# A change to a kernel

A Trainium2 kernel in Tile for eight cores. Each change is traced through the code before it is run; then its result is given, and at the end why.

## The inputs

From the reference program:

~~~python
kernel_name = 'mk_seq_preln_d2_jaxref_r8_4c7b14'
~~~

The reference program's inputs, by name, type and shape, before any split over the cores:

~~~text
L0_attn_z: bfloat16 [4, 1024, 128]
L0_attn_W_qkv: bfloat16 [384, 128]
L0_ffn_w_gate: bfloat16 [352, 128]
L0_ffn_w_up: bfloat16 [352, 128]
L0_ffn_w_down: bfloat16 [128, 352]
L1_attn_w_qkv: bfloat16 [384, 128]
L1_attn_w_out: bfloat16 [128, 128]
L1_attn_b_out: bfloat16 [128]
L1_ffn_router_w: bfloat16 [128, 8]
L1_ffn_w1: bfloat16 [8, 128, 512]
L1_ffn_w2: bfloat16 [8, 512, 128]
L1_ffn_bias: bfloat16 [1, 1, 128]
~~~

## The kernel

This version passes the check below. Parts that the changes do not touch are left out, as marked.

~~~python
import ml_dtypes
import numpy as np
import concourse.bass as bass
import concourse.tile as tile
from concourse import mybir
F32 = mybir.dt.float32
BF = mybir.dt.bfloat16
I32 = mybir.dt.int32
U32 = mybir.dt.uint32
AF = mybir.ActivationFunctionType
OP = mybir.AluOpType
AX = mybir.AxisListType
NPBF = ml_dtypes.bfloat16
SCALE = float(1.0 / np.sqrt(np.float32(8.0)))
EPS = 1e-5
SAFE = 76.0
GROUPS = [list(range(8))]
def input_shard_spec():
    return {"L0_attn_z": (("core_a", "core_b"), None, None)}
def _consts():
    ident = np.eye(128, dtype=np.float32)
    padp = np.zeros((128, 4, 144), np.float32)
# ... lines 23 to 27 left out
    e8 = np.zeros((128, 32), np.float32)
# ... lines 29 to 33 left out
    jmask = np.zeros((128, 2), np.float32)
# ... lines 35 to 39 left out
    io8 = np.tile(np.arange(8, dtype=np.float32)[None], (128, 1))
# ... lines 41 to 60 left out
def _masks():
    k = np.arange(128)[:, None]
    q = np.arange(128)[None]
    big = np.float32(-3e38)
    out = np.zeros((2, 128, 2, 128), np.float32)
    for par in range(2):
        out[par, :, 0] = np.where(k <= q, 0, big)
        out[par, :, 1] = np.where(k < q, 0, big) if par == 0 else np.where(k <= q, 0, big)
    return out.astype(NPBF)
# ... lines 70 to 74 left out
    one = np.ones((128, 128), np.float32)
# ... lines 76 to 87 left out
def kernel(tc: tile.TileContext, ins: dict, outs: list) -> None:
    nc = tc.nc
    PE, DVE, ACT, POOL, SP = nc.tensor, nc.vector, nc.scalar, nc.gpsimd, nc.sync
# ... lines 91 to 99 left out
    with ExitStack() as es:
        cp = es.enter_context(tc.tile_pool(name="cp", bufs=1))
        wk = es.enter_context(tc.tile_pool(name="wk", bufs=2))
        ep = es.enter_context(tc.tile_pool(name="ep", bufs=6))
        pp = es.enter_context(tc.tile_pool(name="pp", bufs=1, space=bass.MemoryType.PSUM))
        def ps_sc(name):
            return pp.tile([128, 2, 512], F32, tag="sc", bufs=3, name=name)
        def ps_av(name):
            return pp.tile([128, 512], F32, tag="av", bufs=1, name=name)
        def ps_ms(name):
            return pp.tile([128, 512], F32, tag="ms", bufs=1, name=name)
        ACT.preload_act_table_set("exp_and_others")
        z = ins["L0_attn_z"]
        x_all = cp.tile([128, 4, 2, 128], BF, name="x_all")
        zv = z[0].rearrange("(n p r) d -> r p n d", p=128, r=2)
        ident = cp.tile([128, 128], BF, name="ident")
        big = cp.tile([128, big_np.shape[1]], BF, name="big")
        small = cp.tile([128, small_np.shape[1]], F32, name="small")
        w0 = cp.tile([128, 3, 128], BF, name="w0")
# ... lines 119 to 125 left out
        ident = ident[:]
        padp = big[:, 0:576].rearrange("p (g c) -> p g c", g=4)
        e8 = big[:, 576:608]
# ... lines 129 to 131 left out
        jmask = small[:, 9:11]
# ... lines 133 to 141 left out
        wq_p = cp.tile([128, 4, 128], BF, name="wq_p")
        wk_p = cp.tile([128, 4, 128], BF, name="wk_p")
        mhalf = cp.tile([128, 4], F32, name="mhalf")
        e_t = cp.tile([128, 16], F32, name="e_t")
        vp0 = cp.tile([128, 2, 4, 16, 32], BF, tag="vp0", name="vp0")
        negm = cp.tile([128, 4, 512], BF, name="negm")
        def ln_stats(blocks):
            nb = len(blocks)
            st = wk.tile([128, nb, 6], F32, tag=f"st{nb}", name="st")
            mv = wk.tile([128, nb, 2], F32, tag=f"mv{nb}", name="mv")
            rs = wk.tile([128, 2, nb], F32, tag=f"rs{nb}", name="rs")
            for i, b in enumerate(blocks):
                DVE.bn_stats(out=st[:, i, :], in_=b)
            for i in range(nb):
                DVE.bn_aggr(out=mv[:, i, :], in_=st[:, i, :])
            POOL.tensor_scalar(out=rs[:, 0, :], in0=mv[:, :, 1], scalar1=EPS, scalar2=None, op0=OP.add)
            POOL.tensor_tensor(out=rs[:, 1, :], in0=rs[:, 0, :], in1=mhalf[:, 0:nb], op=OP.pow)
            return mv, rs
        def ln_apply(o, x, mv, rs, i):
            DVE.tensor_scalar(
                out=o, in0=x, scalar1=mv[:, i, 0:1], scalar2=rs[:, 1, i : i + 1], op0=OP.subtract, op1=OP.mult
            )
        last_q = [None]
        def fp4_steps(x, o, cols, tag, eng=DVE, eng2=None):
            eng2 = eng2 or eng
            nbk = cols // 16
            am = wk.tile([128, 2, nbk], F32, tag=tag + "am", name="am")
            s, inv = am[:, 0, :], am[:, 1, :]
            xb = x.rearrange("p (b k) -> p b k", k=16)
            DVE.tensor_reduce(out=s, in_=xb, axis=AX.X, op=OP.max, apply_absolute_value=True)
            DVE.tensor_scalar(out=s, in0=s, scalar1=1.0 / 6.0, scalar2=1e-12, op0=OP.mult, op1=OP.max)
            DVE.reciprocal(out=inv, in_=s)
            DVE.tensor_scalar(out=inv, in0=inv, scalar1=1.0 - 2.0**-22, scalar2=None, op0=OP.mult)
            v = wk.tile([128, cols], F32, tag=tag + "v", name="fv")
            m = wk.tile([128, cols], F32, tag=tag + "m", name="fm")
            vb = v[:].rearrange("p (b k) -> p b k", k=16)
            eng.tensor_tensor(out=vb, in0=xb, in1=inv.unsqueeze(2).to_broadcast([128, nbk, 16]), op=OP.mult)
            yield
            DVE.tensor_scalar(
                out=m[:].bitcast(I32), in0=v[:].bitcast(I32), scalar1=0x7F800000, scalar2=None, op0=OP.bitwise_and
            )
            DVE.tensor_scalar(out=m[:], in0=m[:], scalar1=1.0, scalar2=1.5 * 2.0**22, op0=OP.max, op1=OP.mult)
            eng.tensor_tensor(out=v[:], in0=v[:], in1=m[:], op=OP.add)
            eng2.tensor_tensor(out=v[:], in0=v[:], in1=m[:], op=OP.subtract)
            last_q[0] = eng2.tensor_tensor(
                out=o.rearrange("p (b k) -> p b k", k=16),
                in0=vb,
                in1=s.unsqueeze(2).to_broadcast([128, nbk, 16]),
                op=OP.mult,
            )
        def fp4(*a):
            for _ in fp4_steps(*a):
                pass
        z0 = cp.tile([128, 2, 4, 128], BF, name="z0")
        zT = cp.tile([128, 2, 512], BF, name="zT")
        zTo = cp.tile([128, 512], BF, name="zTo")
        k0 = [cp.tile([128, 2, 512], BF, tag=f"k_{g}", name=f"k0_{g}") for g in range(4)]
        q0 = [cp.tile([128, 2, 512], BF, tag=f"q_{g}", name=f"q0_{g}") for g in range(4)]
        wq_c = cp.tile([128, 128], BF, name="wq_c")
        wk_c = cp.tile([128, 128], BF, name="wk_c")
        wv_c = cp.tile([128, 128], BF, name="wv_c")
        def fill_w0():
            w0t = ps_ms("w0t")
            for c in range(3):
                PE.matmul(w0t[:, c * 128 : (c + 1) * 128], lhsT=w0[:, c, :], rhs=ident, start=True, stop=True)
            wc_v = w0t[:, 0:384].rearrange("p (h w d) -> p w h d", w=3, d=8)
            wp_v = w0t[:, 0:384].rearrange("p (j g w d) -> p w g j d", j=4, g=4, w=3)
            h8 = lambda t: t[:].rearrange("p (h d) -> p h d", d=8)
            p8 = lambda t: t[:].rearrange("p g (j r) -> p g j r", j=4)[:, :, :, 0:8]
            for g in range(4):
                ACT.copy(out=p8(wk_p)[:, g], in_=wp_v[:, 1, g])
                ACT.copy(out=p8(wq_p)[:, g], in_=wp_v[:, 0, g])
            ACT.copy(out=h8(wv_c), in_=wc_v[:, 2])
            ACT.copy(out=h8(wq_c), in_=wc_v[:, 0])
            ACT.copy(out=h8(wk_c), in_=wc_v[:, 1])
        def q_proj(gs, lo, hi, shift, alloc=ps_ms, first=False):
            qp = alloc("qp")
            w = hi - lo
            for i, g in enumerate(gs):
                PE.matmul(
                    qp[:, i * w : (i + 1) * w],
                    lhsT=wq_p[:, g, :],
                    rhs=zT[:, bass.ds(par_pe, 1), lo:hi] if first else zTo[:, lo:hi],
                    start=True,
                    stop=not shift,
                )
                if shift:
                    PE.matmul(
                        qp[:, i * w : (i + 1) * w], lhsT=ident, rhs=negm[:, g, lo:hi], start=False, stop=True
                    )
            for i, g in enumerate(gs):
                for jp in range(2):
                    DVE.tensor_scalar(
                        out=q0[g][:, jp, lo:hi],
                        in0=qp[:, i * w : (i + 1) * w],
                        scalar1=jmask[:, jp : jp + 1],
                        scalar2=None,
                        op0=OP.mult,
                    )
        def q_late():
            qp = ps_sc("qp")
            for g in range(1, 4):
                o = qp[:, g // 3, (g % 2 == 0) * 256 : (g % 2 == 0) * 256 + 256]
                PE.matmul(o, lhsT=wq_p[:, g, :], rhs=zTo[:, 256:512], start=True, stop=False)
                PE.matmul(o, lhsT=ident, rhs=negm[:, g, 256:512], start=False, stop=True)
            for g in range(1, 4):
                o = qp[:, g // 3, (g % 2 == 0) * 256 : (g % 2 == 0) * 256 + 256]
                for jp in range(2):
                    DVE.tensor_scalar(
                        out=q0[g][:, jp, 256:512], in0=o, scalar1=jmask[:, jp : jp + 1], scalar2=None, op0=OP.mult
                    )
        def k_proj(g, h, eng):
            lo, hi = h * 256, (h + 1) * 256
            kp = ps_ms("kp")
            for r in range(2):
                PE.matmul(
                    kp[:, r * 256 : (r + 1) * 256], lhsT=wk_p[:, g, :], rhs=zT[:, r, lo:hi], start=True, stop=True
                )
            kv = kp[:].rearrange("p (r c) -> p r c", r=2)
            if eng is ACT:
                ACT.activation(out=k0[g][:, :, lo:hi], in_=kv, func=AF.Identity, bias=onescol)
            else:
                return DVE.tensor_scalar(out=k0[g][:, :, lo:hi], in0=kv, scalar1=onescol, scalar2=None, op0=OP.add)
# ... lines 265 to 281 left out
        peak = cp.tile([128, 1], BF, name="peak")
        row = cp.tile([1, 96], F32, name="row")
        flagi = cp.tile([1, 1], I32, name="flagi")
        sqs = [None] * 3
        def score_squares(i):
            b = ps_ms("bk")
            if i < 2:
                PE.matmul(b[:], lhsT=wk_c[:], rhs=zT[:, i, :], start=True, stop=True)
            else:
                PE.matmul(b[:], lhsT=wq_c[:], rhs=zTo[:], start=True, stop=True)
            sqs[i] = wk.tile([128, 512], BF, tag="sq", bufs=3, name="sq")
            DVE.tensor_copy(out=sqs[i][:], in_=b[:])
            return POOL.tensor_tensor(out=sqs[i][:], in0=sqs[i][:], in1=sqs[i][:], op=OP.mult)
        def score_norms():
            nk = ps_ms("nk")
            for i in range(3):
                PE.matmul(
# ... lines 299 to 302 left out
                    stop=True,
                    tile_position=(0, 32 * i),
                    skip_group_check=True,
                )
            for i in range(3):
                DVE.tensor_reduce(
                    out=peak[32 * i : 32 * i + 16, :], in_=nk[32 * i : 32 * i + 16, :], axis=AX.X, op=OP.max
                )
        def score_flag():
            bs = ps_ms("bs")
            PE.matmul(bs[0:1, 0:128], lhsT=peak[:], rhs=ident, start=True, stop=True)
            DVE.tensor_copy(out=row[:], in_=bs[0:1, 0:96])
            DVE.tensor_tensor(out=row[:, 0:16], in0=row[:, 0:16], in1=row[:, 32:48], op=OP.max)
            DVE.tensor_tensor(out=row[:, 0:16], in0=row[:, 0:16], in1=row[:, 64:80], op=OP.mult)
            DVE.tensor_reduce(out=row[:, 16:17], in_=row[:, 0:16], axis=AX.X, op=OP.max)
            DVE.tensor_scalar(
                out=flagi[:], in0=row[:, 16:17], scalar1=(SAFE / SCALE) ** 2, scalar2=None, op0=OP.is_gt
            )
        def find_max():
            for g in range(4):
                q_proj([g], 0, 512, False)
                mx = wk.tile([128, 4, 128], BF, tag="mx_f", bufs=1, name="mx_f")
                DVE.memset(mx[:], 0.0)
                for n in range(4):
                    for j in range(4):
                        fs = ps_sc("fs")
                        for r in range(2):
                            PE.matmul(
                                fs[:, r, :],
                                lhsT=q0[g][32 * j : 32 * j + 32, j % 2, n * 128 : (n + 1) * 128],
                                rhs=k0[g][32 * j : 32 * j + 32, r, :],
                                start=True,
                                stop=True,
                                tile_position=(32 * j, 0),
                            )
                        DVE.tensor_reduce(
                            out=mx[:, n, 32 * j + 8 : 32 * j + 9], in_=fs[:], axis=AX.XY, op=OP.max, negate=True
                        )
                    ft = ps_ms("ft")
                    PE.matmul(ft[:, 0:128], lhsT=mx[:, n, :], rhs=ident, start=True, stop=True)
                    DVE.tensor_copy(out=negm[:, g, n * 128 : (n + 1) * 128], in_=ft[:, 0:128])
        pend = []
        def flush():
            while pend:
                pend.pop(0)()
        def pair(av, g, kt, qf, vt, parts, first, last, mask, after=None, into=None):
            cols = sum(p[3] for p in parts)
            es = []
            for jp in range(2):
                ps = ps_sc("s")
                c = 0
                for r, n, qlo, qn in parts:
                    for t in range(2):
                        PE.matmul(
                            ps[:, t, c : c + qn],
                            lhsT=kt[64 * t : 64 * t + 64, r, n * 128 : (n + 1) * 128],
                            rhs=qf(jp)[64 * t : 64 * t + 64, qlo : qlo + qn],
                            start=not mask or c == 0,
                            stop=not mask,
                            tile_position=(64 * t, 0),
                            skip_group_check=bool(mask),
                        )
                    c += qn
                if mask:
                    for t in range(2):
                        PE.matmul(
                            ps[:, t, :].rearrange("p (a c) -> p a c", a=2)[:, :, 0:128],
                            lhsT=ident,
                            rhs=msk[:, parts[0][0], :].unsqueeze(1).to_broadcast([128, 2, 128]),
                            start=False,
                            stop=True,
                            skip_group_check=True,
                        )
                e = into[jp] if into else ep.tile([128, 2, 512], BF, tag="e", name="e")
                ACT.activation(out=e[:, :, 0:cols], in_=ps[:, :, 0:cols], func=AF.Exp, scale=SCALE)
                es.append(e)
            flush()
            def weigh():
                c = 0
                for i, (r, n, qlo, qn) in enumerate(parts):
                    alo = qlo % 256
                    for t in range(2):
                        for jp in range(2):
                            j = jp + 2 * t
                            PE.matmul(
                                av[32 * j : 32 * j + 32, alo : alo + qn],
                                lhsT=e8 if vt is None else vt[:, r, n, 4 * j + g, :],
                                rhs=es[jp][:, t, c : c + qn],
                                start=first and i == 0,
                                stop=last and i == len(parts) - 1,
                                tile_position=(0, 32 * j),
                                skip_group_check=True,
                            )
                    c += qn
                if after is not None:
                    after()
            if into is None:
                pend.append(weigh)
            return es
        def finish(av, g, ys, part=None):
            if part is None:
                DVE.tensor_copy(out=ys[:, g, :], in_=av[:, 0:256])
            else:
                DVE.tensor_tensor(out=ys[:, g, :], in0=av[:, 0:256], in1=part, op=OP.add)
        def normalise(ys, out_t):
            ps = ps_ms("op")
            for b in range(2):
                for g in range(4):
                    PE.matmul(
                        ps[:, b * 144 : (b + 1) * 144],
                        lhsT=ys[:, g, b * 128 : (b + 1) * 128],
                        rhs=padp[:, g, :],
                        start=g == 0,
                        stop=g == 3,
                    )
            pv = ps[:, 0:288].rearrange("p (b c) -> p b c", b=2)
            rd = wk.tile([128, 2, 16], F32, tag="rd", name="rd")
            DVE.reciprocal(out=rd[:], in_=pv[:, :, 128:144])
            DVE.tensor_tensor(
                out=out_t[:].rearrange("p b (h d) -> p b h d", d=8),
                in0=pv[:, :, 0:128].rearrange("p b (h d) -> p b h d", d=8),
                in1=rd[:].unsqueeze(3).to_broadcast([128, 2, 16, 8]),
                op=OP.mult,
            )
        def l0_units(s, g, ys, alloc=ps_av):
            avs = []
            def one(n, into=None):
                if n == 0 and not avs:
                    avs.append(alloc("av"))
                av = avs[0]
                return pair(
                    av, g, k0[g], lambda jp: q0[g][:, jp, :], vp0,
                    [(r, n, s * 256, 256) for r in range(2)], n == 0, n == 3, False,
                    (lambda: finish(av, g, ys)) if n == 3 else None, into,
                )
            return [lambda into=None, n=n: one(n, into) for n in range(4)]
        def run(thunks, hooks=None, last=True):
            for i, t in enumerate(thunks):
                t()
                if hooks and i in hooks:
                    hooks[i]()
            if last:
                flush()
        def transpose2(x, tag):
            ps = ps_ms("tp")
            for b in range(2):
                PE.matmul(ps[:, b * 128 : (b + 1) * 128], lhsT=x[:, b, :], rhs=ident, start=True, stop=True)
            o = wk.tile([128, 256], BF, tag=tag, name="tps")
            DVE.tensor_copy(out=o[:], in_=ps[:, 0:256])
            return o
        hq = [cp.tile([128, 384], BF, name=f"hq{b}") for b in range(2)]
        wqz = cp.tile([128, 1152], BF, name="wqz")
        wgu = cp.tile([128, 2, 352], BF, name="wgu")
        wdt = cp.tile([128, 3, 128], BF, name="wdt")
        w1t = cp.tile([128, 3, 128], BF, name="w1t")
        w1x = cp.tile([128, 2, 128], BF, name="w1x")
        wot = cp.tile([128, 128], BF, name="wot")
        def quant_weights():
            qw = [
                fp4_steps(wall[:, lo:hi], wqz[:, lo:hi], hi - lo, "fh" if hi - lo == 352 else "fl", POOL)
                for lo, hi in ((0, 352), (352, 704), (704, 1056), (1056, 1120))
            ]
            for a, b in ((0, 1), (2, 3)):
                for _ in range(2):
                    next(qw[a], None)
                    yield
                    next(qw[b], None)
                    yield
        def turn_ffn():
            ps = ps_sc("wt")
            for i in range(2):
                for c in range(3):
                    PE.matmul(
                        ps[:, i, c * 128 : (c + 1) * 128],
                        lhsT=wqz[:, i * 384 + c * 128 : i * 384 + (c + 1) * 128],
                        rhs=ident,
                        start=True,
                        stop=True,
                    )
            DVE.tensor_copy(out=wgu[:], in_=ps[:, :, 0:352])
# ... lines 483 to 502 left out
        x2 = [cp.tile([128, 2, 128], F32, name=f"x2_{s}") for s in range(2)]
        z3T = [cp.tile([128, 256], BF, name=f"z3T_{s}") for s in range(2)]
        z3e = [cp.tile([128, 8, 256], BF, name=f"z3e_{s}") for s in range(2)]
        z3p = [cp.tile([128, 256], BF, name=f"z3p_{s}") for s in range(2)]
        kk = cp.tile([128, 2, 512], BF, name="kk")
        kr = cp.tile([128, 2, 512], BF, name="kr")
        qm = [[cp.tile([128, 1024], BF, name=f"qm_0{jp}") for jp in range(2)], None]
        qr = [[cp.tile([128, 1024], BF, name=f"qr_0{jp}") for jp in range(2)], None]
        def ffn(s, yn):
            x1 = cp.tile([128, 2, 128], F32, name=f"x1_{s}")
# ... lines 513 to 515 left out
            zf = wk.tile([128, 2, 128], F32, tag="zf", bufs=1, name="zf")
            for b in range(2):
                ln_apply(zf[:, b, :], x1[:, b, :], mv, rs, b)
            xq = wk.tile([128, 2, 128], BF, tag="xq", bufs=1, name="xq")
# ... lines 520 to 522 left out
            hT = wk.tile([128, 2, 3, 128], BF, tag="hT", bufs=1, name="hT")
            gus = []
            for b in range(2):
# ... lines 526 to 534 left out
                ex = wk.tile([128, 352], F32, tag="ex", name="ex")
                ACT.activation(out=ex[:], in_=gu[:, 0, 0:352], func=AF.Tanh, scale=0.5)
                gus.append((gu, ex))
            for b in range(2):
                gu, ex = gus[b]
                h = wk.tile([128, 352], F32, tag="h", name="h")
# ... lines 541 to 573 left out
            z3 = wk.tile([128, 2, 128], BF, tag="z3", bufs=1, name="z3")
# ... lines 575 to 587 left out
        def l1_proj(s, r, wide=False):
            if r:
                DVE.tensor_copy(out=z3p[s][:], in_=z3e[s][:, bass.ds(partner, 1), :])
            src = z3p[s] if r else z3T[s]
            cs = slice(s * 256, (s + 1) * 256)
            lo = 0 if r == 0 else 1
            C = rot[:, r, 0, cs]
            S = rot[:, r, 1, cs]
            def mms(p, w):
                for c in range(lo, 2):
                    PE.matmul(p[:, c * 256 : (c + 1) * 256], lhsT=w[:, c, :], rhs=src[:], start=True, stop=True)
            def vmm(v):
                for n in range(2):
                    PE.matmul(
                        v[:, n * 128 : (n + 1) * 128],
                        lhsT=src[:, n * 128 : (n + 1) * 128],
                        rhs=w1t[:, 2, :],
                        start=True,
                        stop=True,
                    )
            if wide:
                two = ps_sc("pw")
                a, b = two[:, 0, :], two[:, 1, :]
                v = two[:, 0, 0:256] if r else ps_ms("pv")[:]
                mms(a, w1t)
                mms(b, w1x)
                vmm(v)
            else:
                a = ps_ms("pa")[:]
                mms(a, w1t)
            DVE.tensor_copy(out=kk[:, r, cs], in_=a[:, 256:512])
            if r == 0:
                qa = wk.tile([128, 256], BF, tag="qa", name="qa")
                qb = wk.tile([128, 256], BF, tag="qb", name="qb")
                DVE.tensor_copy(out=qa[:], in_=a[:, 0:256])
            if not wide:
                b = ps_ms("pb")[:]
                mms(b, w1x)
            t1 = wk.tile([128, 2, 256], BF, tag="rt1", name="rt1")
            t2 = wk.tile([128, 2, 256], BF, tag="rt2", name="rt2")
            DVE.tensor_tensor(
                out=t2[:, lo:2, :],
                in0=b.rearrange("p (c t) -> p c t", c=2)[:, lo:2, :],
                in1=S.unsqueeze(1).to_broadcast([128, 2 - lo, 256]),
                op=OP.mult,
            )
            DVE.tensor_tensor(out=t1[:, 1, :], in0=kk[:, r, cs], in1=C, op=OP.mult)
            DVE.tensor_tensor(out=kr[:, r, cs], in0=t1[:, 1, :], in1=t2[:, 1, :], op=OP.add)
            if r == 0:
                DVE.tensor_tensor(out=t1[:, 0, :], in0=qa[:], in1=C, op=OP.mult)
                DVE.tensor_tensor(out=qb[:], in0=t1[:, 0, :], in1=t2[:, 0, :], op=OP.add)
                qsrc[s] = [qa, qb]
            if not wide:
                v = ps_ms("pv")[:]
                vmm(v)
            DVE.tensor_copy(
                out=vp1[:, r, 2 * s : 2 * s + 2, :, 0:8],
                in_=v[:, 0:256].rearrange("p (n h d) -> p n h d", n=2, d=8),
            )
        def l1_masks(s, g, eng):
            for dst, x in zip((qm[s], qr[s]), qsrc[s]):
                for jp in range(2):
                    i = 4 * jp + g
                    eng.tensor_scalar(
                        out=dst[jp][:, g * 256 : (g + 1) * 256],
                        in0=x[:],
                        scalar1=gmask[:, i : i + 1],
                        scalar2=None,
                        op0=OP.mult,
                    )
        def l1_units(s, g, todo, after, share=None):
            avs = []
            def one(i):
                if i == 0:
                    if share is None:
                        avs.append(ps_av("av")[:])
                    else:
                        if not share[0]:
                            share[0].append(share[2]("av"))
                        avs.append(share[0][0][:, share[1] * 256 : (share[1] + 1) * 256])
                av = avs[0]
                num, r, m = todo[i]
                diag = bool(num and m == s)
                parts = [(r, 2 * m, 0, 256), (r, 2 * m + 1, 128 if diag else 0, 128 if diag else 256)]
                qt = qr[s] if num else qm[s]
                pair(
                    av, g, kr if num else kk,
                    lambda jp: qt[jp][:, g * 256 : (g + 1) * 256],
                    vp1 if num else None, parts, i == 0 and (share is None or share[1] == 0), i == len(todo) - 1, diag,
                    (lambda: after(av, g)) if i == len(todo) - 1 else None,
                )
            return [lambda i=i: one(i) for i in range(len(todo))]
        fin = [cp.tile([128, 2, 128], BF, name=f"fin_{s}") for s in range(2)]
        fall = [cp.tile([128, 2, 8, 128], BF, name=f"fall_{s}") for s in range(2)]
        x3b = [cp.tile([128, 2, 128], F32, name=f"x3b_{s}") for s in range(2)]
        z4T = [None, None]
        oh = cp.tile([128, 4, 2, 8], BF, name="oh")
        pk = cp.tile([128, 4, 2], F32, name="pk")
        def post_attn(s, yn):
            yt = wk.tile([128, 2, 128], BF, tag="yt", bufs=1, name="yt")
# ... lines 688 to 690 left out
            yield
            ops = ps_ms("wo")
            for b in range(2):
                PE.matmul(
# ... lines 695 to 699 left out
                )
            ps = ops[:, 0:256].rearrange("p (b c) -> p b c", b=2)
            x3 = cp.tile([128, 2, 128], F32, name=f"x3_{s}")
            DVE.tensor_tensor(
                out=x3[:], in0=x2[s][:], in1=bo[:].unsqueeze(1).to_broadcast([128, 2, 128]), op=OP.add
            )
            DVE.tensor_tensor(out=x3[:], in0=ps, in1=x3[:], op=OP.add)
            DVE.tensor_tensor(
                out=x3b[s][:], in0=x3[:], in1=mb[:].unsqueeze(1).to_broadcast([128, 2, 128]), op=OP.add
            )
            mv, rs = ln_stats([x3[:, b, :] for b in range(2)])
            z4 = wk.tile([128, 2, 128], BF, tag="z4", bufs=1, name="z4")
# ... lines 712 to 725 left out
            lg = wk.tile([128, 2, 8], F32, tag="lg", name="lg")
            DVE.tensor_copy(out=lg[:], in_=lp[:, 0:16].rearrange("p (b e) -> p b e", b=2))
            v8 = wk.tile([128, 2, 8], F32, tag="v8", name="v8")
            ix = wk.tile([128, 2, 8], U32, tag="ix", name="ix")
            for b in range(2):
                DVE.max(out=v8[:, b, :], in_=lg[:, b, :])
                DVE.max_index(out=ix[:, b, :], in_max=v8[:, b, :], in_values=lg[:, b, :])
            ixf = wk.tile([128, 2, 8], F32, tag="ixf", name="ixf")
# ... lines 734 to 753 left out
            sm = wk.tile([128, 2], F32, tag="smx", name="smx")
            DVE.tensor_reduce(out=sm[:], in_=d8[:, 2 * s : 2 * s + 2, :], axis=AX.X, op=OP.add)
            DVE.reciprocal(out=sm[:], in_=sm[:])
            DVE.tensor_tensor(
                out=pk[:, 2 * s : 2 * s + 2, :],
                in0=d8[:, 2 * s : 2 * s + 2, 0:2],
                in1=sm[:].unsqueeze(2).to_broadcast([128, 2, 2]),
                op=OP.mult,
            )
        d8 = cp.tile([128, 4, 8], F32, name="d8")
        hTm = [[None] * 8, [None] * 8]
        def moe_up(s, e):
            ps = ps_sc("mu")
            for c in range(4):
                PE.matmul(
                    ps[:, c // 2, (c % 2) * 256 : (c % 2) * 256 + 256],
                    lhsT=w1s[:, e, c * 128 : (c + 1) * 128],
                    rhs=z4T[s][:],
                    start=True,
                    stop=True,
                )
            hT = cp.tile([128, 4, 256], BF, tag=f"k_{e}" if s == 0 and e < 4 else f"hm_{s}_{e}", name=f"hm_{s}_{e}")
            ACT.activation(out=hT[:], in_=ps[:].rearrange("p a (b t) -> p (a b) t", b=2), func=AF.Gelu_apprx_tanh)
            hTm[s][e] = hT
        def moe_down(s, c2, ps):
            for i in range(2):
                for b in range(2):
                    for c in range(4):
                        PE.matmul(
                            ps[:, (2 * i + b) * 128 : (2 * i + b + 1) * 128],
                            lhsT=hTm[s][2 * c2 + i][:, c, b * 128 : (b + 1) * 128],
                            rhs=w2s[:, 2 * c2 + i, c, :],
                            start=c == 0,
                            stop=c == 3,
                        )
            if s == 0:
                DVE.tensor_copy(out=both0[0][:, 2 * c2 : 2 * c2 + 2].rearrange("p e b d -> p (e b d)"), in_=ps)
                return
            for i in range(2):
                for b in range(2):
                    e = 2 * c2 + i
                    DVE.scalar_tensor_tensor(
                        out=fin[s][:, b, :] if e == 7 else x3b[s][:, b, :],
                        in0=ps[:, (2 * i + b) * 128 : (2 * i + b + 1) * 128],
                        scalar=gate[:, 2 * s + b, e : e + 1],
                        in1=x3b[s][:, b, :],
                        op0=OP.mult,
                        op1=OP.add,
                    )
        gate = cp.tile([128, 4, 8], F32, name="gate")
        both0 = []
        ohg = cp.tile([128, 8, 64], BF, name="ohg")
        ohf = oh[:].rearrange("p n k e -> p (n k e)")
        def gather_picks():
            with tc.collective(replica_groups=GROUPS, shared_outs=[ohg[:]], sems=1) as cc:
                (recv,) = cc.sems
                inc = cc.remote_dma_broadcast_einops(ohg[:], ohf, remote_sem=recv, repeat="R p f -> S p R f")
                cc.wait_inc(recv, inc, acquire=[ohg[:]])
        def gating():
# ... lines 813 to 822 left out
            pre = wk.tile([128, 4, 16], F32, tag="pre", bufs=1, name="pre")
# ... lines 824 to 832 left out
            kp_ = wk.tile([128, 4, 2, 8], F32, tag="kept", bufs=1, name="kept")
# ... lines 834 to 845 left out
        def spread_gate():
            POOL.tensor_tensor(
                out=both0[1][:, 1],
                in0=ident.unsqueeze(1).to_broadcast([128, 8, 128]),
                in1=gate[:, 1, :].unsqueeze(2).to_broadcast([128, 8, 128]),
                op=OP.mult,
            )
            for e in range(8):
                DVE.tensor_scalar(
                    out=both0[1][:, 0, e, :], in0=ident, scalar1=gate[:, 0, e : e + 1], scalar2=None, op0=OP.mult
                )
        def moe_weigh(acc):
            for b in range(2):
                for e in range(8):
                    PE.matmul(
                        acc[:, b * 128 : (b + 1) * 128],
                        lhsT=both0[1][:, b, e, :],
                        rhs=both0[0][:, e, b, :],
                        start=e == 0,
                        stop=e == 7,
                    )
        def store(s):
            with tc.collective(replica_groups=GROUPS, shared_outs=[fall[s][:]], sems=1) as cc:
                (recv,) = cc.sems
                inc = cc.remote_dma_broadcast_einops(
                    fall[s][:], fin[s][:], remote_sem=recv, repeat="R p n f -> S p n R f"
                )
                cc.wait_inc(recv, inc, acquire=[fall[s][:]])
            ov = out.rearrange("b (n p r) d -> n p b (r d)", p=128, r=2)
            for n in range(2):
                (ACT if s and n else SP).dma_start(
                    out=ov[2 * s + n], in_=fall[s][:, n].rearrange("p (b r) d -> p b (r d)", r=2)
                )
        def ys_tile():
            return wk.tile([128, 4, 256], BF, tag="yn", name="yn")
        ysw = ys_tile()
        EN = mybir.EngineType
        def vp0_fill(n):
            POOL.memset(vp0[:, :, n], 0.0)
            return POOL.memset(vp0[:, :, n, :, 8:9], 1.0)
        def blocks(h):
            return [(r, n) for r in range(2) for n in (2 * h, 2 * h + 1)]
        def normed(h, lns):
            zt = ps_sc("zt")
            for i, (r, n) in enumerate(blocks(h)):
                ln_apply(z0[:, r, n, :], x_all[:, n, r, :], *lns[h], i)
                PE.matmul(zt[:, r, (n % 2) * 128 : (n % 2 + 1) * 128], lhsT=z0[:, r, n, :], rhs=ident, start=True, stop=True)
            return zt
        with tc.manual_schedule(engines={EN.PE, EN.DVE, EN.Activation, EN.Pool}):
            POOL.memset(mhalf[:], -0.5)
            POOL.memset(wk_p[:], 0.0)
            POOL.memset(wq_p[:], 0.0)
            vp0_fill(0)
            lns = []
            for h in range(2):
                lns.append(ln_stats([x_all[:, n, r, :] for r, n in blocks(h)]))
            for n in range(1, 4):
                vp0_fill(n)
            POOL.memset(e_t[:], float(np.e))
            POOL.memset(peak[:], 0.0)
            a_pool = POOL.memset(negm[:], 0.0)
            fill_w0()
            zt = normed(0, lns)
            ACT.copy(out=zT[:, :, 0:256], in_=zt[:, :, 0:256])
            k_proj(0, 0, ACT)
            zt = normed(1, lns)
            q_proj([0], 0, 256, False, ps_av, True)
            us = [l0_units(0, g, ysw) for g in range(4)]
            us[0][0]()
            DVE.tensor_copy(out=zT[:, :, 256:512], in_=zt[:, :, 0:256])
            k_proj(0, 1, DVE)
            v_proj(0)
            us[0][1]()
            v_proj(1)
            DVE.tensor_copy(out=zTo[:], in_=zT[:, bass.ds(par_dve, 1), :])
            us[0][2]()
            a_dve = k_proj(1, 0, DVE)
            q_proj([1, 2], 0, 256, False)
            us[0][3]()
            k_proj(1, 1, DVE)
            us[1][0]()
        with tc.issue_after(a_dve.ins), tc.issue_after(a_pool.ins):
            x_own = cp.tile([128, 4, 128], BF, name="x_own")
            SP.dma_start(out=x_own[:], in_=zv[bass.ds(par_sp, 1)].rearrange("r p n d -> p (r n) d"))
            wall = cp.tile([128, 1120], BF, name="wall")
            vp1 = cp.tile([128, 2, 4, 16, 32], BF, tag="vp1", name="vp1")
# ... lines 932 to 941 left out
            wl1 = cp.tile([128, 3, 128], BF, name="wl1")
            SP.dma_start(out=wl1[:], in_=ins["L1_attn_w_qkv"].rearrange("(c p) d -> p c d", p=128))
            wo_n = cp.tile([128, 128], BF, name="wo_n")
            SP.dma_start(out=wo_n[:], in_=ins["L1_attn_w_out"][:, :])
            bo = cp.tile([128, 128], BF, name="bo")
            SP.dma_start(out=bo[:], in_=ins["L1_attn_b_out"][:].partition_broadcast(128))
            mb = cp.tile([128, 128], BF, name="mb")
            SP.dma_start(out=mb[:], in_=ins["L1_ffn_bias"].rearrange("a b d -> (a b d)").partition_broadcast(128))
            rot = cp.tile([128, 2, 2, 512], BF, name="rot")
            SP.dma_start(out=rot[:], in_=rot_d[bass.ds(par_sp, 1)].rearrange("o p r t c -> p (o r) t c"))
            msk = cp.tile([128, 2, 128], BF, name="msk")
            SP.dma_start(out=msk[:], in_=msk_d[bass.ds(par_sp, 1)].rearrange("o p r c -> p (o r) c"))
            rw = cp.tile([128, 8], BF, name="rw")
            SP.dma_start(out=rw[:], in_=ins["L1_ffn_router_w"][:, :])
            w1s = cp.tile([128, 8, 512], BF, name="w1s")
            w2s = cp.tile([128, 8, 4, 128], BF, name="w2s")
# ... lines 958 to 962 left out
            rkm = cp.tile([128, 3, 8, 128], BF, name="rkm")
            SP.dma_start(out=rkm[:], in_=rank_d[bass.ds(pid_sp, 1)].rearrange("o p t r c -> p (o t) r c"))
        with tc.manual_schedule(engines={EN.PE, EN.DVE, EN.Activation}):
            qw = quant_weights()
            k_proj(2, 0, DVE)
            next(qw)
            us[1][1]()
            k_proj(2, 1, DVE)
            next(qw)
            us[1][2]()
            score_squares(0)
            next(qw)
            us[1][3]()
            score_squares(1)
            next(qw)
            us[2][0]()
            score_squares(2)
            next(qw)
            us[2][1]()
            k_proj(3, 0, DVE)
            next(qw)
            us[2][2]()
            q_proj([3], 0, 256, False)
            next(qw)
            us[2][3]()
            score_norms()
            next(qw)
            us[3][0]()
            k_proj(3, 1, DVE)
            us[3][1]()
            score_flag()
            us[3][2]()
            q_proj([0], 256, 512, False)
            with tc.issue_after(last_q[0].ins):
                POOL.memset(vp1[:], 0.0)
            held = us[3][3]()
            unsafe = nc.values_load(flagi[0:1, 0:1], min_val=0, max_val=16)
            with tc.If(unsafe > 0):
                kept = pend[:]
                pend.clear()
                find_max()
                for g in range(4):
                    q_proj([g], 0, 256, True)
                q_proj([0], 256, 512, True)
                for g in range(3):
                    run(l0_units(0, g, ysw, ps_ms))
                run(us[3][0:3])
                us[3][3](held)
                pend[:] = kept
        flush()
        f = ffn(0, ysw)
        next(f)
        ysw = ys_tile()
        run(
            [t for g in range(4) for t in l0_units(1, g, ysw)],
            {1: q_late, 2: turn_ffn, 3: turn_rest, 5: lambda: next(f, None)},
        )
        l1_proj(0, 0)
        l1_masks(0, 0, DVE)
        for g in range(1, 4):
            l1_masks(0, g, POOL)
        l1_proj(0, 1)
        f = ffn(1, ysw)
        next(f)
        part = cp.tile([128, 4, 256], F32, name="part")
        def save(av, g):
            DVE.tensor_copy(out=part[:, g, :], in_=av[:, 0:256])
        run([t for g in range(4) for t in l1_units(0, g, [(0, 0, 0), (1, 0, 0), (0, 1, 0), (1, 1, 0)], save)], {8: lambda: next(f, None)}, False)
        qm[1] = [cp.tile([128, 1024], BF, tag=f"q_{jp}", name=f"qm_1{jp}") for jp in range(2)]
        qr[1] = [cp.tile([128, 1024], BF, tag=f"q_{2 + jp}", name=f"qr_1{jp}") for jp in range(2)]
        ysw = ys_tile()
        both = [[], []]
        us = [
            l1_units(0, g, [(0, 0, 1), (0, 1, 1)], lambda av, g: finish(av, g, ysw, part[:, g, :]), (both[g // 2], g % 2, (ps_av, ps_ms)[g // 2]))
            for g in range(4)
        ]
        with tc.manual_schedule(engines={EN.PE, EN.Activation}):
            l1_proj(1, 0, True)
            run([u[0] for u in us[0:2]], last=False)
            l1_proj(1, 1, True)
            run([u[0] for u in us[2:4]] + [u[1] for u in us])
        for g in range(4):
            l1_masks(1, g, POOL)
        for _ in post_attn(0, ysw):
            pass
        ysb = ys_tile()
        run([t for g in range(4) for t in l1_units(1, g, [(k, r, m) for r in range(2) for m in range(2) for k in range(2)], lambda av, g: finish(av, g, ysb))])
        ym = cp.tile([128, 2, 16, 128], BF, tag="vp0", name="ymoe")
        both0[:] = [ym[:, i].rearrange(p, **k) for i, (p, k) in enumerate((("p (e b) d -> p e b d", {"b": 2}), ("p (b e) d -> p b e d", {"b": 2})))]
        with tc.manual_schedule(engines={EN.PE, EN.DVE, EN.Activation}):
            f = post_attn(1, ysb)
            next(f)
# ... lines 1055 to 1066 left out
        gather_picks()
        with tc.manual_schedule(engines={EN.PE, EN.DVE, EN.Activation}):
            moe_down(0, 1, ps_av("md")[:])
            moe_up(0, 7)
# ... lines 1071 to 1097 left out
~~~

## The check

Each version is built for the chip and then run in the instruction-level simulator with its race detector on. The run must end, and the outputs must be finite and agree with the reference within bounds. A version can fail by a data race, a semaphore race, a deadlock, NaN or inf, wrong values, a read of memory that it has not written, or a refusal by the build. The simulator fills memory that was never written with NaN and refuses most reads of bytes that still belong to an earlier tile. Tile gives a tile its slot at its first write; tiles of one tag take their slots in the order in which the code first writes them, while other ready work may be reordered; a deadlock over slots is found when the kernel is built.

## Change 1, to the kernel above

~~~diff
--- before.py
+++ after.py
@@ -195,8 +195,10 @@
         z0 = cp.tile([128, 2, 4, 128], BF, name="z0")
         zT = cp.tile([128, 2, 512], BF, name="zT")
         zTo = cp.tile([128, 512], BF, name="zTo")
-        k0 = [cp.tile([128, 2, 512], BF, tag=f"k_{g}", name=f"k0_{g}") for g in range(4)]
-        q0 = [cp.tile([128, 2, 512], BF, tag=f"q_{g}", name=f"q0_{g}") for g in range(4)]
+        k0a = cp.tile([128, 4, 2, 512], BF, tag="kall", name="k0a")
+        k0 = [k0a[:, g] for g in range(4)]
+        q0a = cp.tile([128, 4, 2, 512], BF, tag="qall", name="q0a")
+        q0 = [q0a[:, g] for g in range(4)]
         wq_c = cp.tile([128, 128], BF, name="wq_c")
         wk_c = cp.tile([128, 128], BF, name="wk_c")
         wv_c = cp.tile([128, 128], BF, name="wv_c")
@@ -318,34 +320,11 @@
             DVE.tensor_scalar(
                 out=flagi[:], in0=row[:, 16:17], scalar1=(SAFE / SCALE) ** 2, scalar2=None, op0=OP.is_gt
             )
-        def find_max():
-            for g in range(4):
-                q_proj([g], 0, 512, False)
-                mx = wk.tile([128, 4, 128], BF, tag="mx_f", bufs=1, name="mx_f")
-                DVE.memset(mx[:], 0.0)
-                for n in range(4):
-                    for j in range(4):
-                        fs = ps_sc("fs")
-                        for r in range(2):
-                            PE.matmul(
-                                fs[:, r, :],
-                                lhsT=q0[g][32 * j : 32 * j + 32, j % 2, n * 128 : (n + 1) * 128],
-                                rhs=k0[g][32 * j : 32 * j + 32, r, :],
-                                start=True,
-                                stop=True,
-                                tile_position=(32 * j, 0),
-                            )
-                        DVE.tensor_reduce(
-                            out=mx[:, n, 32 * j + 8 : 32 * j + 9], in_=fs[:], axis=AX.XY, op=OP.max, negate=True
-                        )
-                    ft = ps_ms("ft")
-                    PE.matmul(ft[:, 0:128], lhsT=mx[:, n, :], rhs=ident, start=True, stop=True)
-                    DVE.tensor_copy(out=negm[:, g, n * 128 : (n + 1) * 128], in_=ft[:, 0:128])
         pend = []
         def flush():
             while pend:
                 pend.pop(0)()
-        def pair(av, g, kt, qf, vt, parts, first, last, mask, after=None, into=None):
+        def pair(av, kt, qf, vt, parts, first, last, mask, after=None, into=None, hold=False):
             cols = sum(p[3] for p in parts)
             es = []
             for jp in range(2):
@@ -386,7 +365,7 @@
                             j = jp + 2 * t
                             PE.matmul(
                                 av[32 * j : 32 * j + 32, alo : alo + qn],
-                                lhsT=e8 if vt is None else vt[:, r, n, 4 * j + g, :],
+                                lhsT=e8 if vt is None else vt(r, n, j),
                                 rhs=es[jp][:, t, c : c + qn],
                                 start=first and i == 0,
                                 stop=last and i == len(parts) - 1,
@@ -396,7 +375,7 @@
                     c += qn
                 if after is not None:
                     after()
-            if into is None:
+            if not hold:
                 pend.append(weigh)
             return es
         def finish(av, g, ys, part=None):
@@ -424,6 +403,63 @@
                 in1=rd[:].unsqueeze(3).to_broadcast([128, 2, 16, 8]),
                 op=OP.mult,
             )
+        def redo(av, ys):
+            room = vp1[:].rearrange("p r n h c -> p (r n h c)")
+            kg = room[:, 0:1024].rearrange("p (r c) -> p r c", r=2)
+            qg = room[:, 1024:2048].rearrange("p (j c) -> p j c", j=2)
+            vg = room[:, 2048:3072].rearrange("p (r n j c) -> p r n j c", r=2, n=4, j=4)
+            nm = room[:, 3072:3584]
+            wg = room[:, 3584:3712]
+            mx = cp.tile([128, 4, 128], BF, name="mx")
+            with tc.For_i(0, 4) as g:
+                DVE.tensor_copy(out=kg, in_=k0a[:, bass.ds(g, 1)].rearrange("p o r c -> p (o r) c"))
+                DVE.tensor_copy(out=wg, in_=wq_p[:, bass.ds(g, 1)].rearrange("p o c -> p (o c)"))
+                for r in range(2):
+                    DVE.tensor_copy(
+                        out=vg[:, r],
+                        in_=vp0[:, r].rearrange("p n (j g) c -> p n j g c", g=4)[:, :, :, bass.ds(g, 1)].rearrange(
+                            "p n j o c -> p n (j o) c"
+                        ),
+                    )
+                DVE.memset(mx[:], 0.0)
+                def project(shift):
+                    qp = ps_ms("qp")
+                    PE.matmul(qp[:], lhsT=wg, rhs=zTo[:], start=True, stop=not shift)
+                    if shift:
+                        PE.matmul(qp[:], lhsT=ident, rhs=nm, start=False, stop=True)
+                    for jp in range(2):
+                        DVE.tensor_scalar(
+                            out=qg[:, jp], in0=qp[:], scalar1=jmask[:, jp : jp + 1], scalar2=None, op0=OP.mult
+                        )
+                project(False)
+                for n in range(4):
+                    for j in range(4):
+                        fs = ps_sc("fs")
+                        for r in range(2):
+                            PE.matmul(
+                                fs[:, r, :],
+                                lhsT=qg[32 * j : 32 * j + 32, j % 2, n * 128 : (n + 1) * 128],
+                                rhs=kg[32 * j : 32 * j + 32, r, :],
+                                start=True,
+                                stop=True,
+                                tile_position=(32 * j, 0),
+                            )
+                        DVE.tensor_reduce(
+                            out=mx[:, n, 32 * j + 8 : 32 * j + 9], in_=fs[:], axis=AX.XY, op=OP.max, negate=True
+                        )
+                    ft = ps_ms("ft")
+                    PE.matmul(ft[:, 0:128], lhsT=mx[:, n, :], rhs=ident, start=True, stop=True)
+                    DVE.tensor_copy(out=nm[:, n * 128 : (n + 1) * 128], in_=ft[:, 0:128])
+                project(True)
+                DVE.tensor_copy(out=negm[:, bass.ds(g, 1)].rearrange("p o c -> p (o c)"), in_=nm)
+                DVE.tensor_copy(out=q0a[:, bass.ds(g, 1)].rearrange("p o r c -> p (o r) c"), in_=qg)
+                for n in range(4):
+                    pair(
+                        av, kg, lambda jp: qg[:, jp, :], lambda r, n, j: vg[:, r, n, j, :],
+                        [(r, n, 0, 256) for r in range(2)], n == 0, n == 3, False, into=(kk, kr),
+                    )
+                    flush()
+                DVE.tensor_copy(out=ys[:, bass.ds(g, 1)].rearrange("p o c -> p (o c)"), in_=av[:, 0:256])
         def l0_units(s, g, ys, alloc=ps_av):
             avs = []
             def one(n, into=None):
@@ -431,11 +467,11 @@
                     avs.append(alloc("av"))
                 av = avs[0]
                 return pair(
-                    av, g, k0[g], lambda jp: q0[g][:, jp, :], vp0,
+                    av, k0[g], lambda jp: q0[g][:, jp, :], lambda r, n, j: vp0[:, r, n, 4 * j + g, :],
                     [(r, n, s * 256, 256) for r in range(2)], n == 0, n == 3, False,
                     (lambda: finish(av, g, ys)) if n == 3 else None, into,
                 )
-            return [lambda into=None, n=n: one(n, into) for n in range(4)]
+            return [lambda into=None, n=n: one(n, into) for n in range(4)], avs
         def run(thunks, hooks=None, last=True):
             for i, t in enumerate(thunks):
                 t()
@@ -671,9 +707,9 @@
                 parts = [(r, 2 * m, 0, 256), (r, 2 * m + 1, 128 if diag else 0, 128 if diag else 256)]
                 qt = qr[s] if num else qm[s]
                 pair(
-                    av, g, kr if num else kk,
+                    av, kr if num else kk,
                     lambda jp: qt[jp][:, g * 256 : (g + 1) * 256],
-                    vp1 if num else None, parts, i == 0 and (share is None or share[1] == 0), i == len(todo) - 1, diag,
+                    (lambda r, n, j: vp1[:, r, n, 4 * j + g, :]) if num else None, parts, i == 0 and (share is None or share[1] == 0), i == len(todo) - 1, diag,
                     (lambda: after(av, g)) if i == len(todo) - 1 else None,
                 )
             return [lambda i=i: one(i) for i in range(len(todo))]
@@ -762,6 +798,7 @@
             )
         d8 = cp.tile([128, 4, 8], F32, name="d8")
         hTm = [[None] * 8, [None] * 8]
+        hm4 = []
         def moe_up(s, e):
             ps = ps_sc("mu")
             for c in range(4):
@@ -772,8 +809,10 @@
                     start=True,
                     stop=True,
                 )
-            hT = cp.tile([128, 4, 256], BF, tag=f"k_{e}" if s == 0 and e < 4 else f"hm_{s}_{e}", name=f"hm_{s}_{e}")
-            ACT.activation(out=hT[:], in_=ps[:].rearrange("p a (b t) -> p (a b) t", b=2), func=AF.Gelu_apprx_tanh)
+            if s == 0 and e == 0:
+                hm4.append(cp.tile([128, 4, 4, 256], BF, tag="kall", name="hm_0"))
+            hT = hm4[0][:, e] if s == 0 and e < 4 else cp.tile([128, 4, 256], BF, name=f"hm_{s}_{e}")[:]
+            ACT.activation(out=hT, in_=ps[:].rearrange("p a (b t) -> p (a b) t", b=2), func=AF.Gelu_apprx_tanh)
             hTm[s][e] = hT
         def moe_down(s, c2, ps):
             for i in range(2):
@@ -910,7 +949,7 @@
             k_proj(0, 0, ACT)
             zt = normed(1, lns)
             q_proj([0], 0, 256, False, ps_av, True)
-            us = [l0_units(0, g, ysw) for g in range(4)]
+            us, avl = zip(*[l0_units(0, g, ysw) for g in range(4)])
             us[0][0]()
             DVE.tensor_copy(out=zT[:, :, 256:512], in_=zt[:, :, 0:256])
             k_proj(0, 1, DVE)
@@ -1000,21 +1039,17 @@
             with tc.If(unsafe > 0):
                 kept = pend[:]
                 pend.clear()
-                find_max()
-                for g in range(4):
-                    q_proj([g], 0, 256, True)
-                q_proj([0], 256, 512, True)
-                for g in range(3):
-                    run(l0_units(0, g, ysw, ps_ms))
-                run(us[3][0:3])
-                us[3][3](held)
+                redo(avl[3][0], ysw)
+                DVE.memset(vp1[:], 0.0)
+                for e in held:
+                    DVE.memset(e[:], 0.0)
                 pend[:] = kept
         flush()
         f = ffn(0, ysw)
         next(f)
         ysw = ys_tile()
         run(
-            [t for g in range(4) for t in l0_units(1, g, ysw)],
+            [t for g in range(4) for t in l0_units(1, g, ysw)[0]],
             {1: q_late, 2: turn_ffn, 3: turn_rest, 5: lambda: next(f, None)},
         )
         l1_proj(0, 0)
@@ -1028,8 +1063,9 @@
         def save(av, g):
             DVE.tensor_copy(out=part[:, g, :], in_=av[:, 0:256])
         run([t for g in range(4) for t in l1_units(0, g, [(0, 0, 0), (1, 0, 0), (0, 1, 0), (1, 1, 0)], save)], {8: lambda: next(f, None)}, False)
-        qm[1] = [cp.tile([128, 1024], BF, tag=f"q_{jp}", name=f"qm_1{jp}") for jp in range(2)]
-        qr[1] = [cp.tile([128, 1024], BF, tag=f"q_{2 + jp}", name=f"qr_1{jp}") for jp in range(2)]
+        qall = cp.tile([128, 4, 1024], BF, tag="qall", name="qall")
+        qm[1] = [qall[:, jp] for jp in range(2)]
+        qr[1] = [qall[:, 2 + jp] for jp in range(2)]
         ysw = ys_tile()
         both = [[], []]
         us = [
~~~

### Trace

**Step 1. The hunks in order.**
- Hunk 1: `k0` and `q0` become slices of `k0a` and `q0a`, [128, 4, 2, 512] BF, tags `kall` and `qall`.
- Hunk 2: `find_max` is removed; `pair` loses `g`, takes `vt` as a callable, gains `hold`.
- Hunks 3 and 4: `lhsT` uses `vt(r, n, j)`; `weigh` is queued `if not hold`.
- Hunk 5: new `redo(av, ys)`, a `tc.For_i(0, 4)` over `g`, scratch in `vp1`, exps into `kk` and `kr`, new tile `mx`.
- Hunks 6 and 7: `l0_units` returns its thunks and `avs`; both `pair` callers are adapted.
- Hunks 8 and 9: `hm4` holds one tile of tag `kall` for experts 0 to 3.
- Hunk 10: `us, avl = zip(...)`.
- Hunk 11: the `If` body calls `redo`, zeroes `vp1` and `held`, and restores `pend`.
- Hunk 12: `qm[1]`, `qr[1]` are slices of `qall`.

**Step 2. Sizes of the merged tags.** `k0a` holds 4·2·512 = 4096 elements, 8192 bytes per partition, against four old tiles of 2048 bytes. `hm_0` is 4·4·256 = 4096, equal. `q0a` and `qall` (4·1024) are both 4096. `mx` in `cp` is 1024 bytes and replaces `mx_f` in `wk`, 1024 bytes. Space does not grow.

**Step 3. Can the merged slots deadlock?** `qall` is first written by `l1_masks(1, g, POOL)`. It needs every reader of `q0a` finished; the last is `l0_units(1, 3, ysw)`, run and flushed well before. No l0 unit reads anything of `l1_masks(1, ...)`. `hm_0` is first written by `moe_up(0, 0)`, after the same l0 units. The call of `moe_up(0, 0)` is among the omitted lines; `moe_up(0, 7)` shows only the tail of the sequence. The edges that can be formed all point forward.

**Step 4. Do the new slices fit their users?** `k0[g][:, :, lo:hi]` and `q0[g][:, jp, lo:hi]` keep shapes [128, 2, 256] and [128, 256]. `qm[1][jp]` is [128, 1024], indexed `g * 256 : (g + 1) * 256`. `hT` is now an access pattern in both cases, and `hTm[s][...][:, c, ...]` indexes it correctly. The untagged expert tiles have distinct names, as `x2_0` and `x2_1` do.

**Step 5. Arguments of `pair`.** The l0 call passes `av, k0[g], qf, vt, parts, n == 0, n == 3, False, after, into`, which matches the new order. The l1 call passes nine positionals and ends at `after`. With `hold` always false every call appends `weigh`. The three visible users of `l0_units` are adapted: the `zip`, the `[0]` for `s = 1`, and the removed run in the `If`. `us[3][3]()` still returns `es`, the two `ep` tiles.

**Step 6. The scratch layout.** `vp1` has 2·4·16·32 = 4096 elements. `kg` takes 0 to 1024, `qg` to 2048, `vg` 2·4·4·32 = 1024 to 3072, `nm` to 3584, `wg` to 3712. Nothing overlaps. Before the `If`, `POOL.memset(vp1[:], 0.0)` writes the same tile, so Tile orders the DVE writes behind it. Afterwards `DVE.memset(vp1[:], 0.0)` restores it. The later l1 writes touch columns 0:8 and denominators come from `e8`, so zero elsewhere is what the memset gave before.

**Step 7. Trip g = 0 by hand.** `kg` copies `k0a[:, 0]`, all written since `k_proj(3, 1, DVE)` precedes the flag. `wg` copies `wq_p[:, 0]`. For each `r`, `vg[:, r]` takes `vp0[:, r]` viewed [128, 4, 4, 4, 32] at group `g`, so slot `j` holds head 4·j + g, the old index. The final merge is `(j o)` with `o` of size 1, strides 128 and 32. Does a merge over non-nested strides stand? The passing `zv[bass.ds(par_sp, 1)].rearrange("r p n d -> p (r n) d")` merges a size-1 dimension whose stride does not nest either, so size-1 dimensions are absorbed there; the trailing position is the only difference. The result has three free dimensions on DVE, SBUF to SBUF.

**Step 8. Maxima and shift.** `project(False)` writes 512 fp32 columns, one bank. For each (n, j), `fs` fills two banks, and the reduction writes `mx[:, n, 32j+8]`, up to column 104 of 128. The rest of `mx` is zeroed each trip before the transpose. `nm` gets four blocks of 128, complete before `project(True)` reads it. There the first matmul has `stop=not shift`, the second `start=False`, in the same bank, as the accumulation rule on the Trainium skill's PSUM page wants.

**Step 9. Attention in the loop.** For n = 0 the exps write `kk` and `kr` fully, 2·512 columns each, then `flush()` issues the weighing. `start` holds for r = 0 in each of the four column quadrants; r = 1 and n = 1, 2 accumulate; n = 3 stops. At n = 1 the exp overwrites `kk` while PE may read it; Tile tracks that write-after-read. The copy of `av[:, 0:256]` writes `ys[:, g]`. Trips g = 1, 2 repeat, and g = 3 leaves group 3 complete in `av`. `av` is `avl[3][0]`, live because `us[3][0]` allocated it and the kept closure still uses it.

**Step 10. Is the last unit counted twice?** The kept `weigh` of `us[3][3]` runs after the `If` with `start=False` for n = 3. In the taken branch `redo` already included n = 3. `DVE.memset(e[:], 0.0)` over `held` makes that product zero, so it adds nothing and `finish` rewrites `ys[:, 3]` with the full sum. In the untaken branch `held` is untouched and the sum completes as before. This closes both ways.

**Step 11. State used after the branch.** `q_late` adds `negm[:, g, 256:512]`; `redo` writes `negm` for all g. `q0[0][:, :, 256:512]` is replaced by the shifted `qg`. `kk` and `kr` are overwritten by `l1_proj`, both halves and both parities, before the units that need them. With the branch untaken they receive their first executed write there too. No stale or unwritten bytes reach a reader.

**Step 12. PSUM rotation.** `ms` has one buffer: `qp` and `ft` alternate, each read by DVE before the next first write. `sc` rotates three slots with `fs` and `s`, and none of them outlives its reader. `av` needs no new slot. No circular wait forms.

**Step 13. The loop in the branch.** `For_i(0, 4)` omits the step, and a loop inside `If` inside `manual_schedule` is new in the visible lines. Its back edge is a full barrier of all engines, and `nc.values_load` names no engine, so the printed lines exclude none from the branch. The acceptance of such nesting rests on the builder. The dynamic indices appear only on DVE operands, in range for g = 0 to 3.

**Step 14. Weighing.** No fault with a definite path appeared. The riskiest access is the pending weighing onto a completed `av`, closed by `DVE.memset(e[:], 0.0)`; next is the `(j o)` merge. The remaining risk is a build refusal of the nested loop. The forecast is a pass.

Verdict before the run: it passes the check (chance of passing: 75 in 100).

### Result

The version passed the check.

## Why change 1 passed

A near version deadlocked:

~~~text
concourse.bass_interp.DeadlockException: Deadlock detected!
Tile e_913 (needed by I-804, BassTileLoopBlock from kernel.py::414) is waiting for a slot of tag 'e' (without tag= or offset=, a tile's tag is its name) of pool 'ep' (bufs=6); only 2 of that tag's slots are held (by e_771, e_778), but this control-flow block can't start until as many are free as its body uses.
If the tiles on a line above must be live at the same time, raise bufs= for their tag or give some of them another tag.
Core 0 deadlocked waiting for tile slot e_913 (space=SB, bytes=262144, tag=Some("e_ep_101")) in instruction I-804
[cut]
~~~

From that version to this one:

~~~diff
--- before.py
+++ after.py
@@ -325,5 +325,5 @@
             while pend:
                 pend.pop(0)()
-        def pair(av, kt, qf, vt, parts, first, last, mask, after=None, into=None):
+        def pair(av, kt, qf, vt, parts, first, last, mask, after=None, into=None, hold=False):
             cols = sum(p[3] for p in parts)
             es = []
@@ -376,5 +376,5 @@
                 if after is not None:
                     after()
-            if into is None:
+            if not hold:
                 pend.append(weigh)
             return es
@@ -457,7 +457,7 @@
                     pair(
                         av, kg, lambda jp: qg[:, jp, :], lambda r, n, j: vg[:, r, n, j, :],
-                        [(r, n, 0, 256) for r in range(2)], n == 0, n == 3, False,
-                    )
-                flush()
+                        [(r, n, 0, 256) for r in range(2)], n == 0, n == 3, False, into=(kk, kr),
+                    )
+                    flush()
                 DVE.tensor_copy(out=ys[:, bass.ds(g, 1)].rearrange("p o c -> p (o c)"), in_=av[:, 0:256])
         def l0_units(s, g, ys, alloc=ps_av):
~~~

The risky place is where `redo` keeps its exponentials. Tag `e` of pool `ep` has six slots. In the near version each `pair` in the `For_i` body took fresh `e` tiles: two per call, four calls per trip, eight in all. The message states the rule: the control-flow block "can't start until as many are free as its body uses". Two slots were held, by `e_771` and `e_778`, likely the pair returned as `held` by `us[3][3]()`. That leaves four free. The printed message gives no count for the body; eight tiles are counted from the code. How many of the six slots the block waits for is not printed, but four free ones were too few.

Here `into=(kk, kr)` makes `e = into[jp] if into else ep.tile(...)` take existing `cp` tiles, so the loop body asks for no slot of tag `e`, while the held pair stays live. `kk` and `kr` hold nothing needed yet: `l1_proj` fills them later.

Reusing two buffers requires each weighing to be issued before the next exp overwrites them. The `flush()` moved inside the `n` loop does that, and `if not hold` still queues `weigh` although `into` is given; under the old `if into is None` it would have been dropped. The near run shows only the slot fault; failures from omitting those two edits are not run.

On a chip. No chip run of this version is shown, and a pass in the simulator leaves that open.

The trace in hindsight. The forecast was right, but the deciding danger was not tested. Step 9 records that the exps go to `kk` and `kr`, yet treats it as a write-after-read matter. Step 12 counts PSUM slots and no step counts tag `e`: six slots, two held, none used by the new body.

Step 5 is loosely worded rather than wrong: of its three users of `l0_units` two are adapted, and the third, as the step itself says, was removed.

Step 3 rested partly on left-out lines around `moe_up(0, 0)`. The pass settles the doubts over the `(j o)` merge in step 7 and the nested loop in step 13, both as builder acceptance. Step 10's zeroing of `held` is sound by the code; the result does not show that the branch was taken.

To carry over. When code moves into a loop inside a branch while tiles of a tag are held across the block, check whether its body newly takes slots of that tag, and check that any reused buffer is consumed before its next write.
